# A change to a kernel

A Trainium2 kernel in raw Bass. Each change is traced through the code before it is run; then its result is given, and at the end why.

## The inputs

From the reference program:

~~~python
kernel_name = 'mk_gnn_preln_d2_gnn_r8_da5cb5'
_drawn_inputs = setup_inputs
def setup_inputs(seed: int=0):
    np.random.seed(seed)
    _w = jnp.asarray
    def _rec_inputs():
        import jax
        import jax.numpy as jnp
        _gk = jax.random.key(seed)
        x = -0.0001006 + 1 * jax.random.normal(jax.random.fold_in(_gk, 1), (6250, 96), jnp.float32)
        src = jax.random.randint(jax.random.fold_in(_gk, 2), (100000,), 0, 6250, jnp.int32)
        dst = jnp.minimum((6250 * jax.random.uniform(jax.random.fold_in(_gk, 3), (100000,)) ** 2.0).astype(jnp.int32), 49999)
        _o = jnp.argsort(dst, stable=True)
        src = src[_o]
        dst = dst[_o]
        return (x, src, dst)
    x, src, dst = _rec_inputs()
    def _L0_gnn_setup():
        import jax, jax.numpy as jnp
        import numpy as np
        N_NODES = 6250
        N_EDGES = 100000
        IN_FEATS = 96
        OUT_FEATS = 96
        EPS = 1e-08
        key = jax.random.key(seed)
        k1, k2, k3, k4, k5 = jax.random.split(key, 5)
        feat = jax.random.normal(k1, (N_NODES, IN_FEATS), dtype=jnp.float32)
        src = jax.random.randint(k2, (N_EDGES,), 0, N_NODES, dtype=jnp.int32)
        dst = jax.random.randint(k3, (N_EDGES,), 0, N_NODES, dtype=jnp.int32)
        edge_index = jnp.stack([src, dst], axis=0)
        gain = float(np.sqrt(2.0))
        bound = gain * float(np.sqrt(6.0 / (IN_FEATS + OUT_FEATS)))
        W_self = jax.random.uniform(k4, (OUT_FEATS, IN_FEATS), minval=-bound, maxval=bound, dtype=jnp.float32)
        W_neigh = jax.random.uniform(k5, (OUT_FEATS, IN_FEATS), minval=-bound, maxval=bound, dtype=jnp.float32)
        return {'feat': feat, 'edge_index': edge_index, 'W_self': W_self, 'W_neigh': W_neigh}
    _L0_gnn_all = _L0_gnn_setup()
    _L0_gnn_in = {k: v for k, v in _L0_gnn_all.items() if k in ('W_self', 'W_neigh')}
    del _L0_gnn_all
    def _L1_gnn_setup():
        import jax, jax.numpy as jnp
        import numpy as np
        N_NODES = 6250
        N_EDGES = 100000
        D_MODEL = 96
        HEADS = 4
        key = jax.random.key(seed)
        ks = jax.random.split(key, 6)
        scale = 1.0 / np.sqrt(D_MODEL)
        return {'embeds': jax.random.normal(ks[0], (N_NODES, D_MODEL), dtype=jnp.float32), 'qW': jax.random.normal(ks[1], (D_MODEL, D_MODEL), dtype=jnp.float32) * scale, 'kW': jax.random.normal(ks[2], (D_MODEL, D_MODEL), dtype=jnp.float32) * scale, 'vW': jax.random.normal(ks[3], (D_MODEL, D_MODEL), dtype=jnp.float32) * scale, 'rows': jax.random.randint(ks[4], (N_EDGES,), 0, N_NODES, dtype=jnp.int32), 'cols': jax.random.randint(ks[5], (N_EDGES,), 0, N_NODES, dtype=jnp.int32)}
    _L1_gnn_all = _L1_gnn_setup()
    _L1_gnn_in = {k: v for k, v in _L1_gnn_all.items() if k in ('qW', 'kW', 'vW')}
    del _L1_gnn_all
    return {'x': x, 'src': src, 'dst': dst, 'L0_gnn_W_self': _L0_gnn_in['W_self'], 'L0_gnn_W_neigh': _L0_gnn_in['W_neigh'], 'L1_gnn_qW': _L1_gnn_in['qW'], 'L1_gnn_kW': _L1_gnn_in['kW'], 'L1_gnn_vW': _L1_gnn_in['vW']}
def setup_inputs(seed=0):
    import zlib
    import numpy as np
    out = dict(_drawn_inputs(seed))
    spreads = {}
    factors = {}
    for name, (base, spread) in spreads.items():
        noise = np.random.default_rng([zlib.crc32(name.encode()), seed]).standard_normal(out[name].shape)
        drawn = base * np.exp(spread * noise) if base else spread * noise
        out[name] = jnp.asarray(drawn.astype(out[name].dtype))
    for name, factor in factors.items():
        out[name] = (out[name] * factor).astype(out[name].dtype)
    return out
~~~

## The kernel

This version passes the check below. Parts that the changes do not touch are left out, as marked.

~~~python
import concourse.bass as bass
from concourse import mybir
from contextlib import ExitStack
P = 128
N_NODES = 6250
N_EDGES = 100000
D = 96
HEADS = 4
DH = D // HEADS
EPS_LN = 1e-5
EPS = 1e-8
NB = -(-N_NODES // P)
NPAD = NB * P
TAIL = N_NODES - (NB - 1) * P
BLK = -(-(-(-N_EDGES // P)) // P)
GT = 4
RAWT = -(-(-(-N_EDGES // P)) // GT) * GT
RAW_GROUPS = RAWT // GT
# ... lines 19 to 23 left out
AHEAD = RING * GT
NEXT = 64
# ... lines 26 to 29 left out
C_GROUPS = RAW_GROUPS - A_GROUPS - B_GROUPS
CHUNKS = C_GROUPS
CC = -(-RAWT // CHUNKS)
COLS = CHUNKS * CC
assert CHUNKS % 4 == 0 and A_GROUPS * A_COUNTS == B_GROUPS * B_PLACED == NB - 1 and NB % 4 == 1 and A_COUNTS < CC
assert A_GROUPS % RING == B_GROUPS % RING == C_GROUPS % RING == 0 and COLS <= BLK * P
W0 = D + 1
SPLIT = 3 * D + 2
MID, LOW = D + 1, 2 * D + 1
W1 = D + HEADS
NT7 = 7
STEPS7 = NB // NT7
LOADS = ((0, 2), (2, 5), (5, STEPS7))
HALF = 512
assert NB <= NEXT and GT * 6 <= 24 and NB % NT7 == 0 and max(TILES0, TILES1) <= 2 * HALF
# ... lines 45 to 66 left out
def gnn_program(nc, x, src, dst, w_self, w_neigh, qw, kw, vw, h_table, kv_table, out):
    f32, i32, u16, f16, bf16 = mybir.dt.float32, mybir.dt.int32, mybir.dt.uint16, mybir.dt.float16, mybir.dt.bfloat16
# ... lines 69 to 71 left out
    with ExitStack() as ctx:
        def sb(name, shape, dt):
            return ctx.enter_context(nc.sbuf_tensor(name, shape, dt))
        def sem(name):
            return ctx.enter_context(nc.semaphore(name))
# ... lines 77 to 79 left out
        iota_part_i = sb("iota_part_i", [P, 1], i32)
        iota_part = sb("iota_part", [P, 1], f32)
        ident = sb("ident", [P, P], f32)
        before = sb("before", [P, P], f32)
        ones = sb("ones", [P, P], f32)
# ... lines 85 to 88 left out
        w_in = sb("w_in", [D, 2, D], f32)
        w_qkv = sb("w_qkv", [D, 3 * D], f32)
        edge_src = sb("edge_src", [P, BLK * P], f32)
        edge_dst = sb("edge_dst", [P, BLK * P], f32)
        mask = sb("mask", [P, 4, COLS], f16)
        scan = sb("scan", [P, TILES0], f32)
        position = sb("position", [P, COLS], f32)
        counts = sb("counts", [P, NB], f32)
        units_i = sb("units_i", [P, NB], i32)
# ... lines 98 to 102 left out
        idx0 = sb("idx0", [P, TILES0 + AHEAD], i32)
        local0 = sb("local0", [P, TILES0 + AHEAD], f32)
        idx1 = sb("idx1", [P, TILES1 + AHEAD], i32)
        local1 = sb("local1", [P, TILES1 + AHEAD], f32)
        window = sb("window", [1, 2, 2 * P], i32)
        bucket1 = sb("bucket1", [1, TILES1], i32)
        packed1 = sb("packed1", [1, GROUPS1 + RING], i32)
        slow = sb("slow", [1, 1], i32)
        xs = sb("xs", [P, NB, D], f32)
        h = sb("h", [P, NB, D], f32)
        work = sb("work", [P, NB, D], f32)
        parts = sb("parts", [P, NB, SPLIT], bf16)
# ... lines 115 to 118 left out
        idx_stage = sb("idx_stage", [P, RING, GT], i32)
        loc_stage = sb("loc_stage", [P, RING, GT], f32)
        msg = sb("msg", [P, RING, GT, 2 * D], f32)
        hot = sb("hot", [P, RING, GT, P], f32)
# ... lines 123 to 126 left out
        node_t = sb("node_t", [D, 2, NT7, P], f32)
        flat = lambda t: t.rearrange("p a f -> p (a f)")
        flat3 = lambda t: t.rearrange("p a b f -> p (a b f)")
        raw = flat3(hot[:, :, :, :])[:, 0:2 * BLK * P].bitcast(i32).rearrange("p (k b e) -> p k b e", k=2, b=BLK)
        raw_f = flat3(msg[:, :, :, :])[:, 0:2 * BLK * P].rearrange("p (k b e) -> p k b e", k=2, b=BLK)
# ... lines 132 to 138 stand in the diff
        ints = flat(work[:, :, :])[:, 4 * CPAD:4 * CPAD + TILES0].bitcast(i32)
        bucket = flat(work[:, :, :])[:, 4 * CPAD + TILES0:4 * CPAD + TILES0 + COLS // 2].bitcast(f16)
        parts_h = flat(parts[:, :, :]).bitcast(f16)
        TILE_END, CODE_END, ROW_END = 2 * CC * TILES0, 2 * CC * (TILES0 + 2 * P), 2 * CC * (TILES0 + 3 * P)
        assert ROW_END <= NB * SPLIT
        hot_tile = parts_h[:, 0:TILE_END].rearrange("p (s c t) -> p s c t", s=2, c=CC)
        code_row = parts_h[:, TILE_END:CODE_END].rearrange("p (s c k e) -> p s c k e", s=2, c=CC, k=2)
# ... lines 146 to 151 stand in the diff
        psD = ctx.enter_context(nc.psum_tensor("psD", [P, 2 * HALF], f32))
        BK0 = Bucketing("bk0", sem, edge_dst, edge_src, 9, GROUPS0, (idx0, local0), window[:, 0, :])
        BK1 = Bucketing("bk1", sem, edge_src, edge_dst, 7, TILES1, (idx1, local1), bucket1[:, :])
        s_raw_set = sem("s_raw_set")
        s_edges_in = sem("s_edges_in")
        s_x_set = sem("s_x_set")
        s_x_in = [sem(f"s_x_in{i}") for i in range(len(LOADS))]
# ... lines 159 to 166 left out
        s_w_ready = sem("s_w_ready")
# ... lines 168 to 173 left out
        s_h = sem("s_h")
# ... lines 175 to 177 left out
        s_parts = sem("s_parts")
        s_h_table = sem("s_h_table")
# ... lines 180 to 182 left out
        s_window_row = sem("s_window_row")
        s_window_f = sem("s_window_f")
        s_window_all = sem("s_window_all")
        s_wide = sem("s_wide")
        s_lists0 = sem("s_lists0")
# ... lines 188 to 190 left out
        s_hot0 = sem("s_hot0")
        s_summed0 = sem("s_summed0")
        s_added0 = sem("s_added0")
        s_mean = sem("s_mean")
# ... lines 195 to 200 stand in the diff
        s_kv_made = sem("s_kv_made")
        s_kv_low = sem("s_kv_low")
        s_kv_high = sem("s_kv_high")
        s_residual = sem("s_residual")
# ... lines 205 to 218 left out
        def wait(eng, semaphore, value):
            if not isinstance(value, int) or value > 0:
                eng.wait_ge(semaphore, value)
# ... lines 222 to 232 left out
        def unpack(eng, regs, packed):
            for g, reg in enumerate(regs):
                if g:
                    eng.reg_alu(reg, packed, 6 * g, ALU.logical_shift_right)
                eng.reg_alu(reg, reg if g else packed, NEXT - 1, ALU.bitwise_and)
        bank = lambda ps, k: ps[:, k * HALF:(k + 1) * HALF]
        halves = lambda n: ((0, HALF), (HALF, n)) if n > HALF else ((0, n),)
        tiles_of_step = lambda i: slice(i * NT7, (i + 1) * NT7)
        PER = HALF // D
        A, B, C = A_GROUPS, A_GROUPS + B_GROUPS, RAW_GROUPS
        @block.sync
        def _(sp):
            by_tile = lambda t: t.rearrange("(t p) f -> p t f", p=P)
            def rows_of(a, b, each):
                whole = min(b * NT7, NB - 1)
                each(slice(a * NT7 * P, whole * P), slice(a * NT7, whole))
                if b == STEPS7:
                    each(slice(whole * P, N_NODES), None)
            full = (BLK - 1) * P * P
            rows = (N_EDGES - full) // P
            rest = N_EDGES - full - rows * P
            sp.wait_ge(s_raw_set, 1)
            for k, e in enumerate((src, dst)):
                sp.dma_start(raw[:, k, 0:BLK - 1, :], e[0:full].rearrange("(b p e) -> p b e", p=P, e=P)).then_inc(s_edges_in, 16)
                sp.dma_start(raw[0:rows, k, BLK - 1, :], e[full:full + rows * P].rearrange("(p e) -> p e", e=P)).then_inc(s_edges_in, 16)
                sp.dma_start(raw[rows:rows + 1, k, BLK - 1, 0:rest], e[full + rows * P:N_EDGES].rearrange("(p e) -> p e", p=1)).then_inc(s_edges_in, 16)
            sp.wait_ge(s_x_set, 1)
            for c, (a, b) in enumerate(LOADS):
                def load(rows, tiles):
                    if tiles:
                        sp.dma_start(xs[:, tiles, :], by_tile(x[rows, :])).then_inc(s_x_in[c], 16)
                    else:
                        sp.dma_start(xs[0:TAIL, NB - 1, :], x[rows, :]).then_inc(s_x_in[c], 16)
                rows_of(a, b, load)
            sp.dma_start(w_rows[:, 0, :], w_self).then_inc(s_w_in, 16)
            sp.dma_start(w_rows[:, 1, :], w_neigh).then_inc(s_w_in, 16)
            for k, w in enumerate((qw, kw, vw)):
# ... lines 270 to 279 stand in the diff
                sp.dma_start(by_tile(kv_table[i * NT7 * P:(i + 1) * NT7 * P, :]), kv_stage[:, i % 2, :, :]).then_inc(s_kv_table[i % 2], 16)
            for i in range(STEPS7):
                sp.wait_ge(s_out_ready, i + 1)
                def store(rows, tiles):
                    if tiles:
                        sp.dma_start(by_tile(out[rows, :]), work[:, tiles, :]).then_inc(s_out, 16)
# ... lines 286 to 292 stand in the diff
        @block.gpsimd
        def _(pool):
            nc.gpsimd.iota(iota_part_i[:, :], [[0, 1]], base=0, channel_multiplier=1).then_inc(s_iota, 1)
            nc.gpsimd.iota(iota_i, [[1, TILES0]], base=0, channel_multiplier=0).then_inc(s_iota, 1)
# ... lines 297 to 305 left out
                                bass.IndirectOffsetOnAxis(ap=idx_stage[:, u, g:g + 1], axis=0)).then_inc(gathered[u], 16)
            def low_part(k, i, low):
                t = tiles_of_step(i)
                pool.wait_ge(s_mid, k * STEPS7 + i + 1)
# ... lines 310 to 316 stand in the diff
            with pool.If_ne(r, 0):
                gather(s_staged0, s_gathered0, RAW_GROUPS, GROUPS0, h_table, msg0)
            for i in range(STEPS7):
                t = tiles_of_step(i)
                pool.wait_ge(s_h, STEPS7 + i + 1)
                nc.gpsimd.tensor_tensor(xs[:, t, :], xs[:, t, :], h[:, t, :], ALU.add).then_inc(s_residual, 1)
# ... lines 323 to 330 left out
        def _(act):
            copy = nc.scalar.copy
            def square(k, i):
                act.wait_ge(s_centred, k * STEPS7 + i + 1)
                nc.scalar.activation(h[:, tiles_of_step(i), :], work[:, tiles_of_step(i), :], ACT.Square).then_inc(s_squared, 1)
# ... lines 336 to 341 stand in the diff
            def stage_cols(b, m, slot):
                copy(cols_stage[:, slot, :, :], cols[:, bass.ds(m * CC, CC), :]).then_inc(b.cols_staged, 1)
            def code_chunk(b, m, slot):
                act.wait_ge(b.cols_staged, m + 1)
# ... lines 346 to 356 left out
            def code_steps(b, m, slot):
                code_chunk(b, m, slot)
                copy(cols_stage[:, (slot + 2) % 4, :, :], cols[:, bass.ds(m * CC + 2 * CC, CC), :]).then_inc(b.cols_staged, 1)
            def stage_lists(idx, local, n, u, staged):
                copy(loc_stage[:, u, :], local[:, bass.ds(n * GT, GT)])
                copy(idx_stage[:, u, :], idx[:, bass.ds(n * GT, GT)]).then_inc(staged, 1)
            def restage0(n, u):
                act.wait_ge(s_summed0, n + 1)
                stage_lists(idx0, local0, n + RING, u, s_staged0)
# ... lines 366 to 368 left out
            deviation(0)
            for i in range(STEPS7):
                act.wait_ge(s_h, i + 1)
                copy(parts[:, tiles_of_step(i), 0:D], h[:, tiles_of_step(i), :]).then_inc(s_high, 1)
# ... lines 373 to 379 stand in the diff
                with act.Fori(0, CHUNKS // 4) as i:
                    for c in range(4):
                        code_steps(BK0, i * 4 + c, c)
                act.wait_ge(BK0.lists, 1)
            act.wait_ge(s_lists0, 1)
            for n in range(RING):
                stage_lists(idx0, local0, n, n, s_staged0)
# ... lines 387 to 393 left out
                    n = i * RING + u
                    restage0(n, u)
                    code_steps(BK1, n + (1 - B), (u + 1) % 4)
            with act.If_ne(r, 0):
# ... lines 398 to 421 stand in the diff
                last.then_inc(s_high, 1)
                act.wait_ge(s_kv_made_low, i + 1)
                if i >= 2:
                    act.wait_ge(s_kv_table[i % 2], 16 * (i // 2))
                for k in range(2):
                    last = copy(kv_stage[:, i % 2, 2 * k:2 * k + 2, :], bank(psC, k)[:, 0:4 * D].rearrange("p (t f) -> p t f", f=2 * D))
# ... lines 428 to 432 left out
            def hot_t_out(n, u):
                act.wait_ge(s_hot_t, n + 1)
                wait(act, s_q_edge, n - 1)
                copy(hot_t[:, u % 2, :, :], bank(psA, u % 2).rearrange("p (g e) -> p g e", g=GT)).then_inc(s_hot_t_in, 1)
            def attend_step(n, u):
                act.wait_ge(s_clipped, n + 1)
                wait(act, s_summed1, n - 1)
# ... lines 440 to 448 left out
        def _(dve):
# ... lines 450 to 455 left out
            V.memset(raw[:, :, BLK - 1, :], -1).then_inc(s_raw_set, 1)
            V.memset(xs[:, NB - 1, :], 0.0).then_inc(s_x_set, 1)
            V.memset(ones[:, :], 1.0)
# ... lines 459 to 461 left out
            V.memset(parts[:, :, D:MID], 1.0)
            V.memset(parts[:, :, SPLIT - 1:SPLIT], 0.0)
            V.memset(idx1[:, TILES1:], 0)
            V.memset(local1[:, TILES1:], -1.0)
            V.memset(idx0[:, RAWT:], 0)
            V.memset(local0[:, RAWT:], -1.0)
            V.memset(packed1[:, GROUPS1:], 0)
            V.memset(window[:, :, :], 0)
# ... lines 470 to 475 left out
            V.tensor_scalar(ident[:, :], iota_f[:, :], iota_part[:, :], None, ALU.is_equal).then_inc(s_const, 1)
            over = lambda ap: ap.unsqueeze(2).to_broadcast([P, NT7, D])
            def row_sum(k, i):
                V.tensor_reduce(stat[:, tiles_of_step(i)], xs[:, tiles_of_step(i), :], X, ALU.add).then_inc(s_row_sum, 1)
            def centre(k, i):
                t = tiles_of_step(i)
                dve.wait_ge(s_row_sum, k * STEPS7 + i + 1)
                V.scalar_tensor_tensor(work[:, t, :], over(stat[:, t]), -1.0 / D, xs[:, t, :], ALU.mult, ALU.add).then_inc(s_centred, 1)
            def variance(k, i):
                t = tiles_of_step(i)
                dve.wait_ge(s_squared, k * STEPS7 + i + 1)
                V.tensor_reduce(stat2[:, t], h[:, t, :], X, ALU.add).then_inc(s_var, 1)
            def inverse_deviation(k):
                dve.wait_ge(s_sd, k + 1)
                V.reciprocal(stat2[:, :], stat[:, :]).then_inc(s_rstd, 1)
                dve.wait_ge(s_rstd, k + 1)
# ... lines 492 to 497 stand in the diff
            dsts = raw_f[:, 1, :, :]
            tile_ends = base[:, 0:2 * BLK].rearrange("p (k b) -> p k b", k=2)
            filled = scan[:, 0:BLK * P].rearrange("p (b e) -> p b e", b=BLK)
            V.tensor_reduce(tile_ends[:, 0, :], dsts, X, ALU.max)
            link(V.tensor_scalar(filled, dsts, 0.0, float(2 * NPAD), ALU.is_lt, ALU.mult))
            link(V.tensor_tensor(filled, filled, dsts, ALU.add))
            V.tensor_reduce(tile_ends[:, 1, :], filled, X, ALU.min).then_inc(s_tile_ends, 1)
            for k, (e, ps) in enumerate(((edge_src, psB), (edge_dst, psC))):
                dve.wait_ge(s_edge_t, k + 1)
                V.tensor_copy(e[:, :], ps[:, 0:BLK * P]).then_inc(s_edge, 1)
# ... lines 508 to 514 stand in the diff
            link(V.tensor_copy(gi_min, g_min))
            V.tensor_scalar(gi_max, gi_max, 7, None, ALU.arith_shift_right)
            link(V.tensor_scalar(gi_min, gi_min, 7, None, ALU.arith_shift_right))
            link(V.tensor_scalar(gi_min, gi_min, NB - 1.0, None, ALU.min))
            link(V.tensor_tensor(g_max, gi_max, gi_min, ALU.subtract))
            V.tensor_scalar(gi_max, g_max, 0.0, None, ALU.is_gt).then_inc(s_windows, 1)
            link(V.tensor_reduce(g_min[:, 0:1], g_max, X, ALU.max))
# ... lines 522 to 536 stand in the diff
                        dve.wait_ge(s_x_in[c], 32 if b == STEPS7 else 16)
                if i < STEPS7:
                    row_sum(0, i)
                if 1 <= i <= STEPS7:
# ... lines 541 to 544 left out
            V.tensor_copy(w_in[:, :, :], psA[0:D, 0:2 * D].rearrange("p (w f) -> p w f", w=2)).then_inc(s_w_ready, 1)
            inverse_deviation(0)
            normalise(0)
            for i in range(STEPS7):
                if i + 1 < STEPS7:
                    normalise(i + 1)
# ... lines 551 to 556 stand in the diff
                do(V.tensor_copy(wi, keys))
                do(V.tensor_scalar(wi, wi, 7, None, ALU.arith_shift_right))
                do(V.tensor_copy(bucket[:, :], wi))
                do(V.tensor_copy(wi, others))
                do(V.tensor_scalar(wi, wi, 10, None, ALU.arith_shift_right))
                do(V.tensor_copy(position[:, :], wi))
                do(V.scalar_tensor_tensor(w, position[:, :], -1024.0, others, ALU.mult, ALU.add))
                do(V.tensor_scalar(cols[:, 0:COLS, 3], w, 1.0 / 1024.0, None, ALU.mult))
                do(V.scalar_tensor_tensor(w, bucket[:, :], -float(P), keys, ALU.mult, ALU.add))
                do(V.tensor_scalar(w, w, 1.0, 8.0, ALU.add, ALU.mult))
                do(V.tensor_tensor(cols[:, 0:COLS, 2], w, position[:, :], ALU.add))
                do(V.memset(position[:, :], 0.0))
            def count_bucket(b, k, to):
                return V.tensor_scalar(to, bucket[:, :], iota_f[:, bass.ds(k, 1)], None, ALU.is_equal, ALU.add,
                                       accum_out=counts[:, bass.ds(k, 1)])
            def bucket_starts(b, do):
                V.tensor_copy(units_f[:, :], counts[:, :]).then_inc(b.counts, 1)
                dve.wait_ge(b.totals, 1)
                do(V.tensor_scalar(units_i[:, :], psD[:, NB:2 * NB], float((1 << b.unit_shift) - 1), None, ALU.add))
                do(V.tensor_scalar(units_i[:, :], units_i[:, :], b.unit_shift, None, ALU.arith_shift_right))
                do(V.tensor_copy(units_f[:, :], units_i[:, :]))
                V.tensor_tensor_scan(units_end[:, :], ones[:, 0:NB], units_f[:, :], 0.0, ALU.mult, ALU.add).then_inc(b.units_end, 1)
                dve.wait_ge(b.units_end, 1)
                do(V.tensor_tensor(base[:, :], units_end[:, :], units_f[:, :], ALU.subtract))
                do(V.scalar_tensor_tensor(base[:, :], base[:, :], float(1 << b.unit_shift), psD[:, 0:NB], ALU.mult, ALU.add))
                dve.wait_ge(b.end_t, 1)
                do(V.tensor_copy(end_col[0:NB, :], psD[0:NB, HALF:HALF + 1]))
                V.tensor_scalar(past_end[0:NB, 0:b.units], iota_h[0:NB, 0:b.units], end_col[0:NB, :], None, ALU.is_ge).then_inc(b.past_end, 1)
            def unit_buckets(b, do):
                dve.wait_ge(b.unit_bucket_sum, 1)
                do(V.tensor_scalar(b.unit_bucket[:, 0:b.units], psC[0:1, 0:b.units], NB - 1.0, None, ALU.min))
            places = lambda k: (psA, psC)[k % 2][:, 0:COLS]
            def mask_bucket(b, k, slot):
                V.tensor_scalar(mask[:, slot % 4, :], bucket[:, :], iota_f[:, bass.ds(k, 1)], None, ALU.is_equal).then_inc(b.place, 1)
            def scan_bucket(b, k, slot):
                dve.wait_ge(b.place, k + 1)
                V.tensor_tensor_scan(places(slot), ones[:, 0:1].to_broadcast([P, COLS]), mask[:, slot % 4, :],
                                     base[:, bass.ds(k, 1)], ALU.mult, ALU.add)
            def copy_places(slot):
                return V.copy_predicated(position[:, :], mask[:, slot % 4, :].bitcast(u16), places(slot))
# ... lines 597 to 607 left out
            def rows_and_tiles(b, do):
                wi = ints[:, 0:COLS]
                do(V.tensor_scalar(position[:, :], position[:, :], -1.0, None, ALU.add))
# ... lines 611 to 613 left out
                V.scalar_tensor_tensor(cols[:, 0:COLS, 0], cols[:, 0:COLS, 1], -float(P), position[:, :], ALU.mult, ALU.add).then_inc(b.code_rows, 2)
# ... lines 615 to 626 left out
            def decode(b, staged, do):
                code = scan[:, 0:b.tiles].bitcast(i32)
                wi = ints[:, 0:b.tiles]
                dve.wait_ge(b.code, 1)
                dve.wait_ge(b.cols_staged, staged)
                do(V.tensor_scalar(code, psA[:, 0:b.tiles], 1024.0, None, ALU.mult))
                do(V.tensor_scalar(wi, code, 13, None, ALU.arith_shift_right))
                V.tensor_scalar(b.other_idx[:, 0:b.tiles], code, 8191, None, ALU.bitwise_and)
# ... lines 635 to 641 stand in the diff
                codes(BK0, do)
                start = chain0[0]
                with dve.Fori(0, NB) as k:
                    chain0[0] = k * 1 + start
# ... lines 646 to 649 left out
                do(V.memset(window[:, 1, :], 0))
# ... lines 651 to 662 left out
            window_reg = dve.alloc_register("window")
# ... lines 664 to 672 left out
            def load_window(n):
                dve.reg_load(window_reg, window[0:1, 0, bass.ds(n, 1)])
            def add0(n, u):
                dve.reg_alu(first_bucket, window_reg, NEXT - 1, ALU.bitwise_and)
                dve.reg_alu(two_buckets, window_reg, NEXT, ALU.bitwise_and)
# ... lines 678 to 681 left out
                V.tensor_tensor(sums, sums, bank(psB, u % 2)[:, 0:W0], ALU.add)
                with dve.If_ne(two_buckets, 0):
                    sums = flat(acc[:, bass.ds(w + 1, 1), 0:W0])
                    V.tensor_tensor(sums, sums, bank(psB, u % 2)[:, P:P + W0], ALU.add)
# ... lines 686 to 709 left out
            link(V.scalar_tensor_tensor(packed, tiles_of[:, :, 3], float(NEXT), tiles_of[:, :, 2], ALU.mult, ALU.add))
            link(V.scalar_tensor_tensor(packed, packed, float(NEXT), tiles_of[:, :, 1], ALU.mult, ALU.add))
            link(V.scalar_tensor_tensor(packed, packed, float(NEXT), tiles_of[:, :, 0], ALU.mult, ALU.add))
# ... lines 713 to 731 left out
            link(V.tensor_scalar(stat[:, :], deg, EPS, None, ALU.add))
            link(V.reciprocal(stat2[:, :], stat[:, :]))
            decode(BK1, CHUNKS + 3, link)
            dve.wait_ge(BK1.lists, 1)
# ... lines 736 to 752 stand in the diff
                    dve.wait_ge(s_x1, i + 1)
                    row_sum(1, i)
                if i >= 3:
                    variance(1, i - 3)
# ... lines 757 to 759 left out
            for i in range(STEPS7):
# ... lines 761 to 763 left out
                for k, (a, b) in enumerate(((0, PER), (PER, NT7))):
                    t = slice(i * NT7 + a, i * NT7 + b)
                    last = V.tensor_tensor(work[:, t, :], bank(psB, k)[:, 0:(b - a) * D].rearrange("p (t f) -> p t f", f=D), parts[:, t, 0:D], ALU.subtract)
                last.then_inc(s_rest, 1)
                dve.wait_ge(s_kv_made, i + 1)
                if i >= 2:
                    dve.wait_ge(s_kv_table[i % 2], 16 * (i // 2))
                for k in range(2):
                    a, b = 2 * k + 4, min(2 * k + 6, NT7)
                    last = V.tensor_copy(kv_stage[:, i % 2, a:b, :], bank(psD, k)[:, 0:(b - a) * 2 * D].rearrange("p (t f) -> p t f", f=2 * D))
# ... lines 774 to 776 left out
            def hot1_tile(n, u, g):
                if g == 0:
                    dve.wait_ge(s_staged1, n + 1)
                ins = V.tensor_scalar(hot[:, u % RING, g, :], iota_f[:, :], loc_stage[:, u % RING, g:g + 1], None, ALU.is_equal)
                if g == GT - 1:
                    ins.then_inc(s_hot1, 1)
            def add1_tile(n, u, g):
# ... lines 784 to 787 left out
                wait(dve, s_added1, n * GT + g)
                V.tensor_tensor(sums, sums, bank(psC, u % 2)[:, g * W1:(g + 1) * W1], ALU.add).then_inc(s_added1, 1)
# ... lines 790 to 793 left out
            def attend_step(n, u):
# ... lines 795 to 797 left out
                ins = V.tensor_tensor(prod[:, :, :], bank(psB, u % 2)[:, 0:GT * D].rearrange("p (g f) -> p g f", g=GT),
                                      msg[:, u, :, 0:D], ALU.mult)
# ... lines 800 to 802 left out
                ins = V.tensor_reduce(score[:, u % 2, :], prod[:, :, :].rearrange("p g (h d) -> p (g h) d", d=DH), X, ALU.add)
# ... lines 804 to 812 left out
                wait(dve, s_summed1, n - 1)
                V.tensor_tensor(weighted[:, u % 2, :, 0:D].rearrange("p g (h d) -> p g h d", h=HEADS),
                                msg[:, u, :, D:2 * D].rearrange("p g (h d) -> p g h d", h=HEADS),
                                weighted[:, u % 2, :, D:W1].unsqueeze(3).to_broadcast([P, GT, HEADS, DH]),
                                ALU.mult).then_inc(s_weighted, 1)
# ... lines 818 to 838 left out
            link(V.tensor_scalar(rec[:, :, :], acc[:, 0:NB, D:W1], EPS, None, ALU.add))
# ... lines 840 to 842 left out
            def scale_sums(i):
                t = tiles_of_step(i)
                link(V.tensor_tensor(by_head(work[:, t, :]), by_head(acc[:, t, 0:D]),
                                     rec[:, t, :].unsqueeze(3).to_broadcast([P, NT7, HEADS, DH]), ALU.mult))
            for i in range(STEPS7):
                scale_sums(i)
                t = tiles_of_step(i)
                V.tensor_tensor(work[:, t, :], work[:, t, :], xs[:, t, :], ALU.add).then_inc(s_out_ready, 1)
        @block.tensor
        def _(pe):
            mm = nc.tensor.matmul
            T = nc.tensor.transpose
            pe.wait_ge(s_const, 1)
            pe.wait_ge(s_raw_f, 1)
            for k, ps in ((0, psB), (1, psC)):
                for b in range(BLK):
                    last = T(ps[:, b * P:(b + 1) * P], raw_f[:, k, b, :], ident[:, :])
                last.then_inc(s_edge_t, 1)
            pe.wait_ge(s_tile_ends, 1)
            for k in range(2):
                last = T(psD[0:BLK, k * P:(k + 1) * P], base[:, k * BLK:(k + 1) * BLK], ident[:, :])
            last.then_inc(s_tile_ends_t, 1)
            pe.wait_ge(s_windows, 2)
            mm(psD[0:1, HALF:HALF + 1], ones[0:BLK, 0:1], g_span, start=True, stop=True).then_inc(s_window_all, 1)
            pe.wait_ge(s_window_f, 1)
            mm(psD[:, 0:BLK * P // GT], ones[0:1, :], scan[0:1, 0:BLK * P // GT], start=True, stop=True).then_inc(s_window_all, 1)
            pe.wait_ge(s_w_in, 80)
# ... lines 870 to 875 stand in the diff
                mm(psD[:, NB:2 * NB], ones[:, :], counts[:, :], start=True, stop=True).then_inc(b.totals, 1)
                pe.wait_ge(b.units_end, 1)
                mm(psD[0:NB, HALF:HALF + 1], units_end[0:1, :], ones[0:1, 0:1], start=True, stop=True).then_inc(b.end_t, 1)
                pe.wait_ge(b.past_end, 1)
                for lo, hi in halves(b.units):
                    last = mm(psC[0:1, lo:hi], ones_h[0:NB, :], past_end[0:NB, lo:hi], start=True, stop=True)
                last.then_inc(b.unit_bucket_sum, 1)
            def start_scatter(b):
                pe.wait_ge(b.cols, 1)
                for lo, hi in halves(b.tiles):
                    mm(psA[:, lo:hi], zeros_h[:, :], iota_h[:, lo:hi], start=True, stop=False).then_inc(b.scattered, 1)
            def scatter_chunk(b, m, slot):
                pe.wait_ge(b.hot_tiles, m + 1)
                pe.wait_ge(b.code_rows, m + 3)
                for c in range(CC):
                    for part in range(2):
                        for lo, hi in halves(b.tiles):
                            last = mm(psA[:, lo:hi], code_row[:, slot % 2, c, part, :], hot_tile[:, slot % 2, c, lo:hi],
                                      start=False, stop=False)
                last.then_inc(b.scattered, 1)
            def end_scatter(b):
                for lo, hi in halves(b.tiles):
                    last = mm(psA[:, lo:hi], zeros_h[:, :], iota_h[:, lo:hi], start=False, stop=True)
# ... lines 899 to 905 stand in the diff
                    for c in range(4):
                        scatter_chunk(BK0, i * 4 + c, c)
                end_scatter(BK0)
                pe.wait_ge(BK0.lists, 1)
            pe.wait_ge(s_lists0, 1)
            two_buckets = pe.alloc_register("pe_two_buckets")
            def sum0_half(n, u, half):
                o = bank(psB, u % 2)[:, half * P:half * P + W0]
                for g in range(GT):
                    for k, (lo, hi) in enumerate(((0, W0), (MID, MID + D), (LOW, LOW + D))):
                        last = mm(o[:, 0:hi - lo], hot0[:, u, g, half * P:(half + 1) * P], msg0[:, u, g, lo:hi],
                                  start=(g == 0 and k == 0), stop=(g == GT - 1 and k == 2))
                return last
            def sum_group0(n, u):
                pe.reg_load(two_buckets, window[0:1, 1, bass.ds(n, 1)])
# ... lines 921 to 938 left out
                    scatter_chunk(BK1, n - B, u)
            end_scatter(BK1)
            with pe.If_ne(r, 0):
                with pe.Fori(C // RING, GROUPS0 // RING) as i:
# ... lines 943 to 987 stand in the diff
            q_regs = [pe.alloc_register(f"q_bucket{g}") for g in range(GT)]
            def load_q_buckets(n):
                pe.reg_load(q_packed, packed1[0:1, bass.ds(n, 1)])
                unpack(pe, q_regs, q_packed)
            def transpose_hot(n, u):
                pe.wait_ge(s_hot1, n + 1)
                wait(pe, s_hot_t_in, n - 1)
                for g in range(GT):
                    last = T(bank(psA, u % 2)[:, g * P:(g + 1) * P], hot[:, u % RING, g, :], ident[:, :])
                last.then_inc(s_hot_t, 1)
            def q_of_edges(n, u):
                pe.wait_ge(s_hot_t_in, n + 1)
                wait(pe, s_clipped, n - 1)
                for g in range(GT):
                    b = pe.snap(q_regs[g], min_val=0, max_val=NB - 1)
                    for k in range(3):
                        last = mm(bank(psB, u % 2)[:, g * D:(g + 1) * D], hot_t[:, u % 2, g, :],
                                  flat(parts[:, bass.ds(b, 1), k * D:(k + 1) * D]), start=(k == 0), stop=(k == 2))
                last.then_inc(s_q_edge, 1)
            def sum_weighted(n, u):
                pe.wait_ge(s_weighted, n + 1)
                wait(pe, s_added1, (n - 1) * GT)
                for g in range(GT):
                    last = mm(bank(psC, u % 2)[:, g * W1:(g + 1) * W1], hot[:, u, g, :], weighted[:, u % 2, g, :], start=True, stop=True)
# ... lines 1012 to 1014 left out
            pe.wait_ge(s_parts, 2 * STEPS7)
            load_q_buckets(0)
            q_of_edges(0, 0)
            load_q_buckets(1)
# ... lines 1019 to 1026 stand in the diff
    import concourse.bacc as bacc
    from concourse.bass_utils import run_bass_kernel_spmd
    nc = bacc.Bacc("TRN2", target_bir_lowering=False, num_devices=1)
    given = dict(x=x, src=src, dst=dst, w_self=L0_gnn_W_self, w_neigh=L0_gnn_W_neigh, qw=L1_gnn_qW, kw=L1_gnn_kW, vw=L1_gnn_vW)
# ... lines 1031 to 1035 left out
    h_table = nc.dram_tensor("h_table", (NPAD, SPLIT), mybir.dt.bfloat16, kind="Internal").ap()
    kv_table = nc.dram_tensor("kv_table", (NPAD, 2 * D), mybir.dt.float32, kind="Internal").ap()
    out = nc.dram_tensor("out", (N_NODES, D), mybir.dt.float32, kind="ExternalOutput").ap()
    gnn_program(nc, *args, h_table, kv_table, out)
    r = run_bass_kernel_spmd(nc, [arrays], core_ids=[0])
    return r.results[0]["out"]
~~~

## The check

Each version is built for the chip and then run in the instruction-level simulator with its race detector on. The run must end, and the outputs must be finite and agree with the reference within bounds. A version can fail by a data race, a semaphore race, a deadlock, NaN or inf, wrong values, a read of memory that it has not written, or a refusal by the build. The simulator fills memory that was never written with NaN and refuses most reads of bytes that still belong to an earlier tile.

## Change 1, to the kernel above

~~~diff
--- before.py
+++ after.py
@@ -132,7 +132,6 @@
         iota_i = flat3(msg[:, :, :, :])[:, 2 * BLK * P:2 * BLK * P + TILES0].bitcast(i32)
         msg0 = flat3(msg[:, :, :, :])[:, 0:RING * GT * SPLIT // 2].bitcast(bf16).rearrange("p (r g f) -> p r g f", r=RING, g=GT)
         hot0 = flat3(hot[:, :, :, :]).bitcast(bf16).rearrange("p (r g e) -> p r g e", r=RING, g=GT)
-        mean_t = flat3(hot[:, :, :, :])[0:D, 0:2 * NT7 * P].rearrange("p (k t e) -> p k t e", k=2, t=NT7)
         kv_stage = flat3(msg[:, :, :, :])[:, 0:4 * NT7 * D].rearrange("p (k t f) -> p k t f", k=2, t=NT7)
         CPAD = COLS + 3 * CC
         cols = flat(work[:, :, :])[:, 0:4 * CPAD].rearrange("p (t c) -> p t c", c=4)
@@ -146,6 +145,7 @@
         hot_row = parts_h[:, CODE_END:ROW_END].rearrange("p (s c e) -> p s c e", s=2, c=CC)
         past_end = hot_tile[:, 0, 0, :]
         g_span = units_f[0:BLK, 0:1]
+        g_window = mask[0:BLK, 0, 0:4 * P // GT].bitcast(i32)
         psA = ctx.enter_context(nc.psum_tensor("psA", [P, 2 * HALF], f32))
         psB = ctx.enter_context(nc.psum_tensor("psB", [P, 2 * HALF], f32))
         psC = ctx.enter_context(nc.psum_tensor("psC", [P, 2 * HALF], f32))
@@ -195,6 +195,7 @@
         s_node_t = sem("s_node_t")
         s_node_t_in = sem("s_node_t_in")
         s_dense = sem("s_dense")
+        s_x_self = sem("s_x_self")
         s_x1 = sem("s_x1")
         s_q_made = sem("s_q_made")
         s_kv_made_low = sem("s_kv_made_low")
@@ -270,10 +271,10 @@
                 sp.dma_start(w_qkv[:, k * D:(k + 1) * D], w).then_inc(s_w_in, 16)
             sp.wait_ge(s_windows, 1)
             for k in range(2):
-                sp.dma_start(window[0:1, k, 0:BLK * P // GT], ints[0:BLK, k * P // GT:(k + 1) * P // GT]).then_inc(s_window_row, 16)
-            for a, b in LOADS:
-                sp.wait_ge(s_parts, b)
-                sp.dma_start(by_tile(h_table[a * NT7 * P:b * NT7 * P, :]), parts[:, a * NT7:b * NT7, :]).then_inc(s_h_table, 16)
+                sp.dma_start(window[0:1, k, 0:BLK * P // GT], g_window[:, k * P // GT:(k + 1) * P // GT]).then_inc(s_window_row, 16)
+            for i in range(STEPS7):
+                sp.wait_ge(s_parts, i + 1)
+                sp.dma_start(by_tile(h_table[i * NT7 * P:(i + 1) * NT7 * P, :]), parts[:, tiles_of_step(i), :]).then_inc(s_h_table, 16)
             for i in range(STEPS7):
                 sp.wait_ge(s_kv_low, i + 1)
                 sp.wait_ge(s_kv_high, i + 1)
@@ -286,7 +287,7 @@
                     else:
                         sp.dma_start(out[rows, :], work[0:TAIL, NB - 1, :]).then_inc(s_out, 16)
                 rows_of(i, i + 1, store)
-            sp.wait_ge(s_h_table, 16 * len(LOADS))
+            sp.wait_ge(s_h_table, 16 * STEPS7)
             for j in range(2):
                 sp.wait_ge(s_kv_table[j], 16 * len(range(j, STEPS7, 2)))
             sp.wait_ge(s_out, 16 * (STEPS7 + 1))
@@ -310,7 +311,7 @@
                 nc.gpsimd.tensor_tensor(parts[:, t, low:low + D], work[:, t, :], parts[:, t, low - D:low], ALU.subtract).then_inc(s_parts, 1)
             for i in range(STEPS7):
                 low_part(0, i, LOW)
-            pool.wait_ge(s_h_table, 16 * len(LOADS))
+            pool.wait_ge(s_h_table, 16 * STEPS7)
             pool.reg_mov(goal, 1)
             gather(s_staged0, s_gathered0, 0, RAW_GROUPS, h_table, msg0)
             r = is_slow(pool, "pool_slow")
@@ -336,6 +337,11 @@
             def deviation(k):
                 act.wait_ge(s_var, (k + 1) * STEPS7)
                 nc.scalar.activation(stat[:, :], stat2[:, :], ACT.Sqrt, bias=eps_col[:, :], scale=1.0 / D).then_inc(s_sd, 1)
+            def transposed_out(k):
+                act.wait_ge(s_node_t, k + 1)
+                if k >= 2:
+                    act.wait_ge(*((s_dense, k - 1) if k < 2 * STEPS7 + 2 else (s_kv_made, k - 2 * STEPS7 - 1)))
+                copy(node_t[:, k % 2, :, :], psA[0:D, 0:NT7 * P].rearrange("p (t e) -> p t e", t=NT7)).then_inc(s_node_t_in, 1)
             def mid_part(k, i, mid):
                 act.wait_ge(s_rest, k * STEPS7 + i + 1)
                 copy(parts[:, tiles_of_step(i), mid:mid + D], work[:, tiles_of_step(i), :]).then_inc(s_mid, 1)
@@ -373,7 +379,9 @@
                 if i:
                     mid_part(0, i - 1, MID)
             mid_part(0, STEPS7 - 1, MID)
-            act.wait_ge(s_h_table, 16 * len(LOADS))
+            for i in range(STEPS7):
+                transposed_out(i)
+            act.wait_ge(s_h_table, 16 * STEPS7)
             r = is_slow(act, "act_slow")
             with act.If_ne(r, 0):
                 start_codes(BK0)
@@ -398,24 +406,16 @@
                 with act.Fori(C // RING, GROUPS0 // RING) as i:
                     for u in range(RING):
                         restage0(i * RING + u, u)
-            transposed = lambda ps: ps[0:D, 0:NT7 * P].rearrange("p (t e) -> p t e", t=NT7)
             for i in range(STEPS7 + 2):
                 if i < STEPS7:
-                    act.wait_ge(s_node_t, i + 1)
-                    wait(act, s_dense, i - 1)
-                    copy(node_t[:, i % 2, :, :], transposed(psA))
-                    copy(mean_t[:, i % 2, :, :], transposed(psB)).then_inc(s_node_t_in, 1)
+                    transposed_out(STEPS7 + i)
                 if i >= 2:
                     square(1, i - 2)
             deviation(1)
-            def h1_t_out(i):
-                act.wait_ge(s_node_t, STEPS7 + i + 1)
-                wait(act, s_kv_made, i - 1)
-                copy(node_t[:, i % 2, :, :], transposed(psA)).then_inc(s_node_t_in, 1)
-            h1_t_out(0)
+            transposed_out(2 * STEPS7)
             for i in range(STEPS7):
                 if i + 1 < STEPS7:
-                    h1_t_out(i + 1)
+                    transposed_out(2 * STEPS7 + i + 1)
                 act.wait_ge(s_q_made, i + 1)
                 for k, (a, b) in enumerate(((0, PER), (PER, NT7))):
                     last = copy(parts[:, i * NT7 + a:i * NT7 + b, 0:D], bank(psB, k)[:, 0:(b - a) * D].rearrange("p (t f) -> p t f", f=D))
@@ -492,6 +492,13 @@
             def normalise(i):
                 t = tiles_of_step(i)
                 V.scalar_tensor_tensor(h[:, t, :], work[:, t, :], 0.0, over(stat2[:, t]), ALU.max, ALU.mult).then_inc(s_h, 1)
+            def add_product(k, done):
+                i = k % STEPS7
+                dve.wait_ge(s_dense, k + 1)
+                for j, (a, b) in enumerate(((0, PER), (PER, NT7))):
+                    xt = xs[:, i * NT7 + a:i * NT7 + b, :]
+                    last = V.tensor_tensor(xt, xt, bank(psC, j)[:, 0:(b - a) * D].rearrange("p (t f) -> p t f", f=D), ALU.add)
+                last.then_inc(done, 1)
             dve.wait_ge(s_edges_in, 96)
             V.tensor_copy(raw_f, raw).then_inc(s_raw_f, 1)
             dve.wait_ge(s_raw_f, 1)
@@ -508,7 +515,7 @@
             dve.wait_ge(s_tile_ends_t, 1)
             G = P // GT
             g_max, g_min = position[0:BLK, 0:G], position[0:BLK, G:2 * G]
-            gi_max, gi_min = ints[0:BLK, G:2 * G], ints[0:BLK, 0:G]
+            gi_max, gi_min = g_window[:, G:2 * G], g_window[:, 0:G]
             V.tensor_reduce(g_max, psD[0:BLK, 0:P].rearrange("p (g t) -> p g t", t=GT), X, ALU.max)
             link(V.tensor_reduce(g_min, psD[0:BLK, P:2 * P].rearrange("p (g t) -> p g t", t=GT), X, ALU.min))
             V.tensor_copy(gi_max, g_max)
@@ -522,15 +529,6 @@
             V.tensor_scalar(g_span, g_min[:, 0:1], 1.0, None, ALU.is_gt).then_inc(s_windows, 1)
             dve.wait_ge(s_window_all, 1)
             V.tensor_scalar(slow[:, :], psD[0:1, HALF:HALF + 1], 1.0, None, ALU.mult).then_inc(s_wide, 1)
-            dve.wait_ge(s_window_row, 32)
-            V.tensor_copy(scan[0:1, 0:BLK * G], window[0:1, 0, 0:BLK * G]).then_inc(s_window_f, 1)
-            V.scalar_tensor_tensor(window[0:1, 0, 0:BLK * G], window[0:1, 1, 0:BLK * G], float(NEXT), window[0:1, 0, 0:BLK * G], ALU.mult, ALU.add)
-            V.tensor_scalar(idx0[:, 0:RAWT], edge_src[:, 0:RAWT], 0.0, None, ALU.max)
-            dve.wait_ge(s_window_all, 2)
-            V.scalar_tensor_tensor(
-                local0[:, 0:RAWT].rearrange("p (g t) -> p g t", t=GT),
-                psD[:, 0:RAW_GROUPS].unsqueeze(2).to_broadcast([P, RAW_GROUPS, GT]), -float(P),
-                edge_dst[:, 0:RAWT].rearrange("p (g t) -> p g t", t=GT), ALU.mult, ALU.add).then_inc(s_lists0, 1)
             for i in range(STEPS7 + 3):
                 for c, (a, b) in enumerate(LOADS):
                     if i == a:
@@ -551,6 +549,17 @@
                 t = tiles_of_step(i)
                 dve.wait_ge(s_high, i + 1)
                 V.tensor_tensor(work[:, t, :], h[:, t, :], parts[:, t, 0:D], ALU.subtract).then_inc(s_rest, 1)
+            dve.wait_ge(s_window_row, 32)
+            V.tensor_copy(scan[0:1, 0:BLK * G], window[0:1, 0, 0:BLK * G]).then_inc(s_window_f, 1)
+            V.scalar_tensor_tensor(window[0:1, 0, 0:BLK * G], window[0:1, 1, 0:BLK * G], float(NEXT), window[0:1, 0, 0:BLK * G], ALU.mult, ALU.add)
+            V.tensor_scalar(idx0[:, 0:RAWT], edge_src[:, 0:RAWT], 0.0, None, ALU.max)
+            dve.wait_ge(s_window_all, 2)
+            V.scalar_tensor_tensor(
+                local0[:, 0:RAWT].rearrange("p (g t) -> p g t", t=GT),
+                psD[:, 0:RAW_GROUPS].unsqueeze(2).to_broadcast([P, RAW_GROUPS, GT]), -float(P),
+                edge_dst[:, 0:RAWT].rearrange("p (g t) -> p g t", t=GT), ALU.mult, ALU.add).then_inc(s_lists0, 1)
+            for i in range(STEPS7):
+                add_product(i, s_x_self)
             def codes(b, do):
                 keys, others = b.key[:, 0:COLS], b.other[:, 0:COLS]
                 w, wi = scan[:, 0:COLS], ints[:, 0:COLS]
@@ -635,7 +644,7 @@
                 V.tensor_scalar(b.local[:, 0:b.tiles], wi, -1.0, None, ALU.add).then_inc(b.lists, 1)
             r = is_slow(dve, "dve_slow")
             dve.wait_ge(s_lists0, 1)
-            dve.wait_ge(s_h_table, 16 * len(LOADS))
+            dve.wait_ge(s_h_table, 16 * STEPS7)
             with dve.If_ne(r, 0):
                 chain0 = [0]
                 do = lambda ins: link(ins, BK0.step, chain0)
@@ -736,17 +745,13 @@
             def mean(i):
                 t = tiles_of_step(i)
                 V.scalar_tensor_tensor(work[:, t, :], acc[:, t, 0:D], EPS, over(stat2[:, t]), ALU.add, ALU.mult).then_inc(s_mean, 1)
-            def add_x1(i):
-                dve.wait_ge(s_dense, i + 1)
-                for k, (a, b) in enumerate(((0, PER), (PER, NT7))):
-                    xt = xs[:, i * NT7 + a:i * NT7 + b, :]
-                    last = V.tensor_tensor(xt, xt, bank((psC, psD)[i % 2], k)[:, 0:(b - a) * D].rearrange("p (t f) -> p t f", f=D), ALU.add)
-                last.then_inc(s_x1, 1)
-            for i in range(STEPS7):
-                mean(i)
+            mean(0)
+            mean(1)
             for i in range(STEPS7 + 3):
+                if i + 2 < STEPS7:
+                    mean(i + 2)
                 if i < STEPS7:
-                    add_x1(i)
+                    add_product(STEPS7 + i, s_x1)
                 if 1 <= i <= STEPS7:
                     centre(1, i - 1)
                 if i < STEPS7:
@@ -870,6 +875,25 @@
             for k in range(2):
                 last = T(psA[0:D, k * D:(k + 1) * D], w_rows[:, k, :], ident[0:D, 0:D])
             last.then_inc(s_w_t, 1)
+            def transpose_step(k, made, i, source):
+                pe.wait_ge(made, i + 1)
+                wait(pe, s_node_t_in, k)
+                for t in range(NT7):
+                    last = T(psA[0:D, t * P:(t + 1) * P], source[:, k % STEPS7 * NT7 + t, :], ident[:, :])
+                last.then_inc(s_node_t, 1)
+            def product_of_steps(k, made, source, weights, added):
+                transpose_step(k, made, 0, source)
+                for i in range(STEPS7):
+                    if i + 1 < STEPS7:
+                        transpose_step(k + i + 1, made, i + 1, source)
+                    pe.wait_ge(s_node_t_in, k + i + 1)
+                    wait(pe, added, i)
+                    for t in range(NT7):
+                        last = mm(bank(psC, t // PER)[:, (t % PER) * D:(t % PER + 1) * D], node_t[:, (k + i) % 2, t, :], weights,
+                                  start=True, stop=True)
+                    last.then_inc(s_dense, 1)
+            pe.wait_ge(s_w_ready, 1)
+            product_of_steps(0, s_h, h, w_in[:, 0, :], s_x_self)
             def bucket_totals(b):
                 pe.wait_ge(b.counts, 1)
                 mm(psD[:, 0:NB], before[:, :], counts[:, :], start=True, stop=True)
@@ -899,7 +923,6 @@
                 last.then_inc(b.code, 1)
             r = is_slow(pe, "pe_slow")
             with pe.If_ne(r, 0):
-                pe.wait_ge(s_w_ready, 1)
                 bucket_totals(BK0)
                 start_scatter(BK0)
                 with pe.Fori(0, CHUNKS // 4) as i:
@@ -943,45 +966,22 @@
                     for u in range(RING):
                         sum_group0(i * RING + u, u)
             pe.wait_ge(BK1.lists, 1)
-            def transpose_h_mean(i):
-                pe.wait_ge(s_mean, i + 1)
-                wait(pe, s_node_t_in, i)
-                for source, ps in ((h, psA), (work, psB)):
-                    for t in range(NT7):
-                        last = T(ps[0:D, t * P:(t + 1) * P], source[:, i * NT7 + t, :], ident[:, :])
-                last.then_inc(s_node_t, 1)
-            transpose_h_mean(0)
+            product_of_steps(STEPS7, s_mean, work, w_in[:, 1, :], s_x1)
+            transpose_step(2 * STEPS7, s_h, STEPS7, h)
             for i in range(STEPS7):
                 if i + 1 < STEPS7:
-                    transpose_h_mean(i + 1)
-                pe.wait_ge(s_node_t_in, i + 1)
-                wait(pe, s_x1, i - 1)
-                for t in range(NT7):
-                    o = bank((psC, psD)[i % 2], t // PER)[:, (t % PER) * D:(t % PER + 1) * D]
-                    mm(o, node_t[:, i % 2, t, :], w_in[:, 0, :], start=True, stop=False)
-                    last = mm(o, mean_t[:, i % 2, t, :], w_in[:, 1, :], start=False, stop=True)
-                last.then_inc(s_dense, 1)
-            def transpose_h1(i):
-                pe.wait_ge(s_h, STEPS7 + i + 1)
-                pe.wait_ge(s_node_t_in, STEPS7 + i)
-                for t in range(NT7):
-                    last = T(psA[0:D, t * P:(t + 1) * P], h[:, i * NT7 + t, :], ident[:, :])
-                last.then_inc(s_node_t, 1)
-            transpose_h1(0)
-            for i in range(STEPS7):
-                if i + 1 < STEPS7:
-                    transpose_h1(i + 1)
-                pe.wait_ge(s_node_t_in, STEPS7 + i + 1)
+                    transpose_step(2 * STEPS7 + i + 1, s_h, STEPS7 + i + 1, h)
+                pe.wait_ge(s_node_t_in, 2 * STEPS7 + i + 1)
                 pe.wait_ge(s_rest, STEPS7 + i)
                 for t in range(NT7):
-                    last = mm(bank(psB, t // PER)[:, (t % PER) * D:(t % PER + 1) * D], node_t[:, i % 2, t, :], w_qkv[:, 0:D], start=True, stop=True)
+                    last = mm(bank(psB, t // PER)[:, (t % PER) * D:(t % PER + 1) * D], node_t[:, (2 * STEPS7 + i) % 2, t, :], w_qkv[:, 0:D], start=True, stop=True)
                 last.then_inc(s_q_made, 1)
                 wait(pe, s_kv_low, i)
                 for t in range(NT7):
                     if t == 4:
                         last.then_inc(s_kv_made_low, 1)
                         wait(pe, s_kv_high, i)
-                    last = mm(bank(psC if t < 4 else psD, t // 2 % 2)[:, (t % 2) * 2 * D:(t % 2 + 1) * 2 * D], node_t[:, i % 2, t, :],
+                    last = mm(bank(psC if t < 4 else psD, t // 2 % 2)[:, (t % 2) * 2 * D:(t % 2 + 1) * 2 * D], node_t[:, (2 * STEPS7 + i) % 2, t, :],
                               w_qkv[:, D:3 * D], start=True, stop=True)
                 last.then_inc(s_kv_made, 1)
             q_packed = pe.alloc_register("q_packed")
@@ -1019,8 +1019,8 @@
             def attend_step(n, u):
                 q_of_edges(n + 1, u + 1)
                 load_q_buckets(n + 2)
+                transpose_hot(n + 2, u + 2)
                 sum_weighted(n, u)
-                transpose_hot(n + 2, u + 2)
             rounds(pe, GROUPS1, attend_step)
 def kernel(x, src, dst, L0_gnn_W_self, L0_gnn_W_neigh, L1_gnn_qW, L1_gnn_kW, L1_gnn_vW):
     import numpy as np
~~~

### Trace

1. Hunks in order.
- Aliases: `mean_t` (in `hot`) goes. `g_window` is added, an i32 view of `mask[0:BLK, 0, 0:4 * P // GT]`. Semaphore `s_x_self` is added.
- SP: the window DMAs read `g_window` instead of `ints`. The `h_table` stores become seven, one per step, and every final count becomes `16 * STEPS7`.
- ACT: `transposed_out(k)`, k = 0..20, copies psA to `node_t[:, k % 2]`.
- DVE: `add_product` is new. The window block (`s_window_row`, `s_window_f`, `s_window_all`, `s_lists0`) moves from before the layer-norm loop to after the `s_rest` loop. `mean` is now issued two steps ahead.
- PE: `transpose_step` and `product_of_steps` use psA and psC. The self product runs right after the weight transposes. The old psB/psD products go.

2. Sizes. N_NODES = 6250 gives NB = 49 and STEPS7 = 7. N_EDGES = 100000 gives 782 rows of 128, so BLK = 7, RAWT = 784 and RAW_GROUPS = 196. PER = 512 // 96 = 5, and G = 32.

3. `g_window`. 4 * 128 / 4 = 128 f16 elements are 64 i32 elements, at the start of a tensor of its own. `gi_min` takes 0:32 and `gi_max` takes 32:64, and the DMA for k reads `k*32:(k+1)*32`. VectorE writes these before `s_windows` reaches 1, and SP waits for that. Is a second writer of `mask` near? The printed one is `mask_bucket`, which comes after DVE's `dve.wait_ge(s_window_row, 32)`. Each DMA adds 16, so both must land. This closes on that wait. The old place, `ints` in `work`, would now be overwritten by `centre`, which explains the move.

4. `h_table`. Seven stores of 16 make 112. ACT, Pool, DVE and SP all wait for `16 * STEPS7` = 112, and store i waits `s_parts >= i + 1`. The counts agree.

5. The moved window block. Which engine consumes its increments? PE's program, unchanged by any hunk, reads in order:
`pe.wait_ge(s_windows, 2)`, a one-column matmul,
`pe.wait_ge(s_window_f, 1)`, the matmul into `psD[:, 0:BLK * P // GT]`,
`pe.wait_ge(s_w_in, 80)`, then the two `w_rows` transposes into psA with `last.then_inc(s_w_t, 1)`.
So `s_w_t` can rise only after `s_window_f` has reached 1.

6. Who raises `s_window_f`? The only printed increment is DVE's `V.tensor_copy(scan[0:1, 0:BLK * G], window[0:1, 0, 0:BLK * G]).then_inc(s_window_f, 1)`. In the old text it stood before the layer-norm loop. In the new text it stands after that loop, after the `w_in` copy, after `inverse_deviation(0)`, and after the loop that waits on `s_high`.

7. Does DVE need PE's weights before reaching that copy? In between stands `V.tensor_copy(w_in[:, :, :], psA[0:D, 0:2 * D]...).then_inc(s_w_ready, 1)`, which reads exactly the psA columns that PE's two transposes write. The four lines just before it (541 to 544) are left out. The loop ends with `if 1 <= i <= STEPS7:`, whose body must be `centre(0, i - 1)`. A variance pair like the printed `if i >= 3: variance(1, i - 3)` fills two more lines, and one line remains for a wait before the psA read. No other printed line consumes `s_w_t`, whose only printed producer is the transpose. The data dependency itself is plain: a correct copy of `w_in` needs that wait.

8. Running the two engines by hand. DVE passes `s_windows` = 2 and `s_window_all` = 1, writes `slow`, then runs the norm with ACT: row_sum 0..6, centre, variance. None of these needs PE. It reaches the `w_in` copy and waits for `s_w_t` = 1. PE has issued its first window matmul and stands at `pe.wait_ge(s_window_f, 1)` with the value 0. The transposes sit behind that wait in PE's own stream, and the `s_window_f` copy sits behind the `w_in` copy in DVE's. Neither value can change.

9. Can something else free PE? SP's window DMAs land after `s_windows` = 1 and raise `s_window_row` to 32, but the `s_window_f` increment is tied to the DVE instruction, not to the DMA. ACT's `deviation(0)` raises only `s_sd`, and Pool then waits on `s_mid`. No printed path reaches `s_window_f`. Could PE run the transposes early? The Trainium skill's TensorE page allows LDWEIGHTS to be pulled ahead of matmuls, but matmuls stay in program order, and a transpose is a matmul there. The cycle stands on every schedule. In the version before, DVE raised `s_window_f` ahead of the loop, so PE was past that wait before DVE asked for the weights.

10. Remaining places: `node_t` slots. `transposed_out(k)` for k = 2..15 waits `s_dense >= k - 1`, so product k - 2, the last user of slot k % 2, is done. At k = 16 it waits `s_kv_made >= 1`, which is the QKV step with index 14, on slot 0. At k = 14 it waits `s_dense >= 13`, product 12. These close.

11. psA and psC. `transpose_step(k)` waits `s_node_t_in >= k`, so psA has been copied out; 7 * 128 = 896 columns span two banks, and 128-wide pieces do not cross at 512. In psC, tiles 0..4 use bank 0 (480 columns) and tiles 5 and 6 use bank 1. Product i waits `added >= i`, so the preceding sum has been read. For the second phase `s_x1` starts at 0, and the previous self sums precede `s_mean` in DVE's stream. These close.

12. `work` in the second phase. `mean(i + 2)` writes tiles two steps ahead. `centre(1, i - 1)` overwrites the tiles of step i - 1 after `add_product` for that step waited on `s_dense`, which follows their transposes. This closes. `transpose_hot` moved ahead of `sum_weighted` writes psA, not psC, and slot `(u + 2) % 2` is guarded by `s_hot_t_in`.

13. Weighing. The slot, bank and count checks close. The ring of step 8 does not: PE holds the weight transposes behind `s_window_f`, while DVE now raises `s_window_f` only after consuming those transposes. It is met early, does not depend on timing, and comes before any new product runs. Only if the unseen line held no wait would the first symptom instead be a read of psA that nothing has written yet. The forecast is a deadlock.

Verdict before the run: it deadlocks (chance of passing: 3 in 100).

### Result

The version deadlocked.

~~~text
DeadlockException: Deadlock detected!
simulate(): machine quiescent with 44 timeline(s) still parked — deadlock:
  core 0 I-1254: parked on SemWait { wait: SyncWait { sync_type: semaphore, id: 145, ant_name: Some("s_w_t"), wait_mode: sem_ge_imm, wait_value: Some(1), wait_reg: None }, receive_overhead_ns: 7 }
  core 0 I-131: parked on SemWait { wait: SyncWait { sync_type: semaphore, id: 156, ant_name: Some("s_mid"), wait_mode: sem_ge_imm, wait_value: Some(1), wait_reg: None }, receive_overhead_ns: 35 }
[cut]
~~~

## Trying a fix

Step 8's ring: the message parks I-1254 on `s_w_t` >= 1; the `s_mid` line is downstream. PE's window broadcast must follow the weight transposes, yet precede `product_of_steps(0, ...)`, whose second product needs `s_x_self`, raised after DVE's `s_window_all` wait.

~~~diff
--- before.py
+++ after.py
@@ -870,10 +870,10 @@
             pe.wait_ge(s_windows, 2)
             mm(psD[0:1, HALF:HALF + 1], ones[0:BLK, 0:1], g_span, start=True, stop=True).then_inc(s_window_all, 1)
-            pe.wait_ge(s_window_f, 1)
-            mm(psD[:, 0:BLK * P // GT], ones[0:1, :], scan[0:1, 0:BLK * P // GT], start=True, stop=True).then_inc(s_window_all, 1)
             pe.wait_ge(s_w_in, 80)
             for k in range(2):
                 last = T(psA[0:D, k * D:(k + 1) * D], w_rows[:, k, :], ident[0:D, 0:D])
             last.then_inc(s_w_t, 1)
+            pe.wait_ge(s_window_f, 1)
+            mm(psD[:, 0:BLK * P // GT], ones[0:1, :], scan[0:1, 0:BLK * P // GT], start=True, stop=True).then_inc(s_window_all, 1)
             def transpose_step(k, made, i, source):
                 pe.wait_ge(made, i + 1)
~~~

`s_w_t` now rises without `s_window_f`, so DVE can copy `w_in`, normalise and reach the window block; PE then answers with `s_window_all` = 2 before any product. `scan` and psD have no new printed writer in between. A risk remains in the left-out attention steps: `transpose_hot(n + 2, u + 2)` now precedes `sum_weighted(n, u)` and may wait on a hot tile that DVE makes later. A pass is likelier than not. Chance of passing: 83 in 100.

The patched version passed the check.

The run confirms that DVE and PE now pass both waits, and the try's worry about `transpose_hot`, a guess at left-out lines, raised no failure. No run tested that hunk alone, and the patched version was not run on a chip. The patch cures the fault. It keeps the whole first self product behind `pe.wait_ge(s_window_f, 1)`. The try's "must" is too strict there: by its own reason only the product of the second step and those after it need the broadcast first. DVE's `scan` copy, with its wait on `s_window_row`, could instead return before the loop, undoing part of the move (not run).

## Why change 1 failed

Each engine's stream meets its waits in order, as the code shows, so an increment cannot come before an earlier wait in its own stream. The kernel before the change was protected because DVE made the `scan` copy before it asked for the weights. The Trainium skill's page on hangs names unsatisfiable waits as a cause, so a chip would hang too (not run).

The trace in hindsight. The forecast was right. Steps 5 to 8 decided it, and step 9 found no other way to raise `s_window_f`.

Step 1's "The old psB/psD products go" is inexact: the old dense products used psC and psD, while psB took the transposes of the mean. Step 5's "unchanged by any hunk" holds for the lines it quotes, not for all of PE's program, to which the change adds the new products.

Step 7 rested on left-out lines: it inferred a DVE wait on `s_w_t` from the read of psA. The message bears the inference out, though it does not name the engine. Step 13's alternative of an unordered psA read falls away. The slot, bank and count checks of steps 10 to 12 recount correctly, and the patched version keeps those lines.

To carry over. When a block holding a semaphore increment is moved later in one engine's program, list what that engine now waits for before the increment, and check whether any of those things depends, directly or through other engines, on work that the engine awaiting the increment does only after its own wait.
